# A change to a kernel

A Trainium2 kernel in Tile for eight cores. Each change is traced through the code before it is run; then its result is given, and at the end why.

## The inputs

From the reference program:

~~~python
kernel_name = 'mk_flamingo_gated_d2_seqx_r4_b9f3e1'
~~~

The reference program's inputs, by name, type and shape, before any split over the cores:

~~~text
x: bfloat16 [32, 112, 256]
ctx_512: bfloat16 [32, 375, 128]
g_xattn: bfloat16 [2]
g_ffn: bfloat16 [2]
L0_xattn_Wq: bfloat16 [256, 256]
L0_xattn_bq: bfloat16 [256]
L0_xattn_Wk: bfloat16 [128, 256]
L0_xattn_bk: bfloat16 [256]
L0_xattn_Wv: bfloat16 [128, 256]
L0_xattn_bv: bfloat16 [256]
L0_xattn_Wo: bfloat16 [256, 256]
L0_xattn_bo: bfloat16 [256]
L0_ffn_wf: bfloat16 [256, 256]
L0_ffn_uf: bfloat16 [256, 256]
L0_ffn_bf: bfloat16 [256]
L0_ffn_wi: bfloat16 [256, 256]
L0_ffn_ui: bfloat16 [256, 256]
L0_ffn_bi: bfloat16 [256]
L0_ffn_wc: bfloat16 [256, 256]
L0_ffn_uc: bfloat16 [256, 256]
L0_ffn_bc: bfloat16 [256]
L0_ffn_wo: bfloat16 [256, 256]
L0_ffn_uo: bfloat16 [256, 256]
L0_ffn_bo: bfloat16 [256]
L0_ffn_in_c: bfloat16 [256]
L1_xattn_Wq: bfloat16 [256, 1024]
L1_xattn_Wk: bfloat16 [128, 1024]
L1_xattn_Wv: bfloat16 [128, 1024]
L1_xattn_Wo: bfloat16 [1024, 256]
L1_xattn_bo: bfloat16 [256]
L1_ffn_centroids: bfloat16 [64, 256]
L1_ffn_expert_biases: bfloat16 [64]
L1_ffn_Ws_up: bfloat16 [256, 128]
L1_ffn_Ws_down: bfloat16 [128, 256]
L1_ffn_W_up: bfloat16 [64, 256, 128]
L1_ffn_W_down: bfloat16 [64, 128, 256]
~~~

## The kernel

This version passes the check below. Parts that the changes do not touch are left out, as marked.

~~~python
import bisect
import concourse.bass as bass
from concourse import mybir
from concourse.kernels.custom_comms.mesh import tile_mesh_allgather_device
BF = mybir.dt.bfloat16
F32 = mybir.dt.float32
ACT = mybir.ActivationFunctionType
OP = mybir.AluOpType
AX = mybir.AxisListType
LAT = {("PE", "ACT"): 200, ("PE", "DVE"): 220, ("ACT", "DVE"): 160, ("ACT", "PE"): 230, ("ACT", "ACT"): 170,
       ("DVE", "DVE"): 128, ("DVE", "PE"): 248, ("DVE", "ACT"): 170, ("PE", "PE"): 200}
ENG = ("PE", "ACT", "DVE", "POOL", "SP")
class _LazyAP:
    def __init__(self, base, chain):
        self.base, self.chain = base, chain
    def __getitem__(self, ix):
        return _LazyAP(self.base, self.chain + [("__getitem__", (ix,), {})])
    def rearrange(self, *a, **k):
        return _LazyAP(self.base, self.chain + [("rearrange", a, k)])
    def unsqueeze(self, *a, **k):
        return _LazyAP(self.base, self.chain + [("unsqueeze", a, k)])
    def to_broadcast(self, *a, **k):
        return _LazyAP(self.base, self.chain + [("to_broadcast", a, k)])
    def resolve(self, final=False):
        ap = self.base.ap(final)
        for nm, a, k in self.chain:
            ap = getattr(ap, nm)(*a, **k)
        return ap
class _Lazy(_LazyAP):
    def __init__(self, S, n, dt, hold):
        self.S, self.n, self.dt, self.hold = S, n, dt, hold
        self.base, self.chain = self, []
        self.place = None
        self.ops = []
    def ap(self, final):
        pl = self.place if final else (0 if self.n == 1 else 4)
        if pl < 4:
            ap = self.S.singles[pl][:, :]
        else:
            t = self.S.pairs[(pl - 4) // 2]
            ap = t[:, 0, :] if self.n == 1 else t[:, :, :]
        return ap.bitcast(self.dt) if self.dt != F32 else ap
class _Lane:
    def __init__(self):
        self.s, self.e = [], []
    def find(self, t, c):
        i = bisect.bisect_right(self.e, t)
        while i < len(self.s):
            if self.s[i] - t >= c:
                return t
            t = max(t, self.e[i])
            i += 1
        return t
    def add(self, t, c):
        i = bisect.bisect_right(self.s, t)
        self.s.insert(i, t)
        self.e.insert(i, t + c)
    def rm(self, t):
        i = bisect.bisect_right(self.s, t) - 1
        assert self.s[i] == t
        del self.s[i], self.e[i]
# ... lines 62 to 77 left out
def _elems(r):
    s = {r[3]}
    dims = r[5]
    for st, n in dims[:-1]:
        s = {x + st * i for x in s for i in range(n)}
    return s
def _mask(r):
    import numpy as np
    a = np.array([r[3]])
    for st, n in r[5][:-1]:
        a = (a[:, None] + st * np.arange(n)[None, :]).reshape(-1)
    return a
def _dense(r):
    size = r[4] - r[3]
    n = 1
    for st, k in r[5]:
        n *= k
    return n >= size
WINDOW, NEED = 2600, 2900
_MEMO = {}
LAST = []
# ... lines 99 to 116 left out
    def __init__(self, S, eng):
        self._S, self._eng = S, eng
    def __getattr__(self, name):
        def call(*a, **k):
            return self._S.record(self._eng, name, a, k)
        return call
class Sched:
# ... lines 124 to 133 left out
        self.ops = []
        self.floor = 0
        self.actfloor = 0
# ... lines 137 to 140 left out
        self.PE, self.V, self.A, self.G, self.SP = (_Proxy(self, e) for e in ("PE", "DVE", "ACT", "POOL", "SP"))
    def psum(self, n=1, dt=None, hold=False):
        L = _Lazy(self, n, dt or F32, hold)
        return L
    def _cost(self, eng, name, out, ins, kw):
# ... lines 146 to 153 left out
        if eng == "PE":
            r = kw.get("lhsT")
            if r is not None and r.partition_size() < 128 and "tile_position" in kw:
                n = n / 2
            return max(27, n / self.pef + 2)
        if eng == "ACT":
            return (52 if psrc else 93) + n / 1.2
        if eng == "DVE":
            if name in ("bn_stats", "max", "tensor_reduce"):
                n = 1
                for d in ins[0].shape[1:]:
                    n *= d
            md = 1
            if allbf:
                if psrc:
                    md = 2 if name in ("tensor_copy", "tensor_scalar", "tensor_scalar_mul") else 1
                elif name in ("tensor_copy", "tensor_scalar", "memset"):
                    md = 4
                elif name == "tensor_tensor":
                    md = 2
            if name == "memset":
# ... lines 175 to 177 left out
            return 68 + n / 0.96 / md
        if eng == "POOL":
            if name == "tensor_tensor" and n == 1:
                return 510
            return 30 + n * (0.86 if name in ("memset", "affine_select") else 2.0)
        return 60
    def mkop(self, eng, name, a, k):
        op = _Op()
        op.eng, op.calls = eng, [(eng, name, a, k)]
        lz, reads, writes, insr, out = [], [], [], [], None
        items = [("out" if i == 0 else "in", v) for i, v in enumerate(a)] + \
                [("out" if kk in ("out", "accum_out") else "in", v) for kk, v in k.items()]
        for role, v in items:
            if isinstance(v, _LazyAP):
                lz.append((v.base, role))
                ap = v.resolve()
            elif isinstance(v, bass.AP):
                ap = v
                if ap.space == bass.MemoryType.DRAM:
                    if ap.name.startswith("scr"):
                        (writes if role == "out" else reads).append((ap.name, 0, 1, 0, 1, None))
                else:
                    (writes if role == "out" else reads).append(_region(ap))
            else:
                continue
            if role == "out" and out is None:
                out = ap
            elif role == "in":
                insr.append(ap)
        op.reads, op.writes, op.lz = reads, writes, lz
        op.cost = self._cost(eng, name, out, insr, k)
        op.dma = None
        op.after = []
        if name == "dma_start":
            n = 1
            for d in out.shape:
                n *= d
            op.dma = max(60, n * 2 / 330.0)
            self.dmas.append(op)
            if len(self.dmas) > 8:
                op.after.append(sorted(self.dmas[:-1], key=lambda o: o.end)[-8] if False else self.dmas[-9])
        op.lat, op.alts, op.seq, op.floor = None, None, 0, 0
        return op
    def record(self, eng, name, a, k):
        op = self.mkop(eng, name, a, k)
        return self.push(op)
    def push(self, op):
        if self.grp is not None:
            g = self.grp
            if g[0] is None:
                g[0] = op
            else:
                o = g[0]
                assert o.eng == op.eng
                o.calls += op.calls
                o.cost += op.cost
                o.reads += op.reads
                o.writes += op.writes
                o.lz += op.lz
            return g[0]
        if self.cur is not None:
            self.cur.append(op)
        else:
            self.place_unit([op])
        return op
    def any_copy(self, out, in_):
        op = self.mkop("DVE", "tensor_copy", (out, in_), {})
        alt = self.mkop("ACT", "mul", (out, in_, 1.0), {})
        op.alts = [alt]
        return self.push(op)
    def any_addcol(self, out, in_, col, colf):
        op = self.mkop("DVE", "tensor_scalar", (out, in_, col, None, OP.add), {})
        alt = self.mkop("ACT", "activation", (out, in_, ACT.Identity), {"bias": colf})
        alt.cost += 92
        op.alts = [alt]
        return self.push(op)
    def any_scale(self, out, in_, c):
        op = self.mkop("DVE", "tensor_scalar", (out, in_, c, None, OP.mult), {})
        op.alts = [self.mkop("ACT", "mul", (out, in_, c), {})]
        return self.push(op)
    def func(self, eng, cost, fn, reads, writes, lat):
        op = _Op()
        op.eng, op.calls, op.cost = eng, [(None, fn, (), {})], cost
        op.reads, op.writes, op.lz = [_region(r) for r in reads], [_region(w) for w in writes], []
        op.lat, op.alts, op.after, op.dma, op.floor = lat, None, [], None, 0
        return self.push(op)
    class _Ctx:
        def __init__(s, enter, leave):
            s.enter, s.leave = enter, leave
        def __enter__(s):
            s.enter()
        def __exit__(s, *a):
            if a[0] is None:
                s.leave()
    def unit(self):
        def enter():
            assert self.cur is None
            self.cur = []
        def leave():
            ops, self.cur = self.cur, None
            self.place_unit(ops)
        return Sched._Ctx(enter, leave)
    def group(self):
        def enter():
            assert self.grp is None
            self.grp = [None]
        def leave():
            op, self.grp = self.grp[0], None
            self.push(op)
        return Sched._Ctx(enter, leave)
    def _lat(self, src, dst):
        if src.lat is not None:
            return src.lat
        return LAT.get((src.eng, dst), 0 if src.eng == dst and src.eng in ("SP", "POOL") and src.dma is None else 210)
    def _ready(self, op, eng, tmin):
        t = max(tmin, self.floor, op.floor)
        if eng == "ACT":
            t = max(t, self.actfloor)
        for o in op.after:
            t = max(t, o.end + self._lat(o, eng))
        for r in op.reads:
            for (w, o) in self.hist.get(r[0], ((), ()))[0]:
                tt = o.end + self._lat(o, eng)
                if tt > t and o is not op and _overlap(w, r):
                    t = tt
        for w in op.writes:
            h = self.hist.get(w[0])
            if h:
                for lst in h:
                    for (r, o) in lst:
                        tt = o.end + self._lat(o, eng)
                        if tt > t and o is not op and _overlap(w, r):
                            t = tt
        for L, role in op.lz:
            for o in L.ops:
                if o is op:
                    continue
                if o.eng == "PE" and eng == "PE":
                    t = max(t, o.end)
                elif o.eng != eng or eng != "PE":
                    rr = any(l is L and ro == "out" for l, ro in o.lz)
                    if rr or role == "out":
                        t = max(t, o.end + self._lat(o, eng))
        return t
    def _place_op(self, op, tmin, journal):
        best = None
        for v in [op] + (op.alts or []):
            r = self._ready(v, v.eng, tmin)
            st = self.lanes[v.eng].find(r, v.cost)
# ... lines 327 to 329 left out
        if v is not op:
            op_alt = op.alts
            for f in ("eng", "calls", "cost", "reads", "writes", "lz"):
                a, b = getattr(op, f), getattr(v, f)
# ... lines 334 to 337 left out
        op.end = st + op.cost
# ... lines 339 to 366 left out
    MARGIN = 260
    def _conflict(self, bank, s, e, hold):
        if self.hold_from[bank] is not None:
            if e > self.hold_from[bank]:
                return 1e12
        if hold:
            return max([b[1] + self.MARGIN for b in self.banks[bank] if b[1] + self.MARGIN > s], default=None)
        c = None
        for (bs, be) in self.banks[bank]:
            if bs - self.MARGIN < e and s < be + self.MARGIN:
                c = max(c or 0, be + self.MARGIN)
        return c
    def _banks_for(self, L):
        if L.hold:
            return [[b] for b in range(4)]
        return ([[b] for b in range(4)] if L.n == 1 else []) + [[4, 5], [6, 7]]
# ... lines 383 to 451 left out
    def _slack(self, ops):
        fl = [o for o in ops if o.lz]
        pe = [o for o in fl if o.eng == "PE"]
        ot = [o for o in fl if o.eng != "PE"]
        if not pe or not ot:
            return 0
        return min(o.start for o in ot) - max(o.end for o in pe) - 230
    def release(self, L):
        e = max(o.end for o in L.ops)
        for b in [L.place]:
            self.banks[b].append((self.hold_from[b], e))
            self.hold_from[b] = None
    def bulk(self, t, out, in_):
        f, self.floor = self.floor, t
        fl = out
        while len(fl.shape) > 2:
            fl = fl[:, 0]
        self.V.memset(fl[:, 0:1], 0.0)
        self.SP.dma_start(out=out, in_=in_)
        self.floor = f
    def keep_busy(self, t0, t1, lhsT, rhs):
        lane = self.lanes["PE"]
        work = sorted((o.start, o.cost, self._cols(o)) for o in self.ops if o.eng == "PE")
        import collections
        q, tot, i = collections.deque(), 0.0, 0
        added = []
        gaps = [(e, s) for e, s in zip(lane.e, lane.s[1:]) if s - e > 170 and e >= t0 and s <= t1]
        for e, s in gaps:
            while i < len(work) and work[i][0] < e:
                q.append(work[i])
                tot += work[i][2]
                i += 1
            while q and q[0][0] < e - WINDOW:
                tot -= q.popleft()[2]
            room = s - e - 110
            t = e + 30
            while room > 60 and tot < NEED:
                n = int(min(448, room * 1.9))
                op = self.mkop("PE", "matmul", (self.singles[3][:, 0:n],), dict(lhsT=lhsT, rhs=rhs[:, 0:n], start=True, stop=True))
                op.start = op.lane_t = t
                op.cost = n / 1.9
                op.end = t + op.cost
                op.seq = len(self.ops) + len(added)
                added.append(op)
                q.append((t, op.cost, n))
                tot += n
                t = op.end + 5
                room = s - t - 80
        print("fillers", len(added), sum(o.cost for o in added))
        self.ops += added
    def _cols(self, o):
        n = 0
        for _, nm, a, k in o.calls:
            x = a[0].resolve() if isinstance(a[0], _LazyAP) else a[0]
            m = 1
            for d in x.shape[1:]:
                m *= d
            l = k.get("lhsT")
            n += m * (l.partition_size() / 128.0 if l is not None else 1)
        return n
    def emit(self):
        for op in sorted(self.ops, key=lambda o: (o.start, o.seq)):
            for eng, name, a, k in op.calls:
                if eng is None:
                    name()
                    continue
                a = [v.resolve(True) if isinstance(v, _LazyAP) else v for v in a]
                k = {kk: v.resolve(True) if isinstance(v, _LazyAP) else v for kk, v in k.items()}
                getattr(self.real[eng], name)(*a, **k)
GROUPS = [list(range(8))]
NB = 4
Q = 112
PS = 14
KC = 125
D = 256
CD = 128
E = 64
PEF = 1.9
FILL_END = 95000
ER = 32
def input_shard_spec():
    return {}
def kernel(tc, ins, outs):
    nc = tc.nc
    ins = {k: v[tuple(slice(None) for _ in v.shape)] for k, v in ins.items()}
    out = outs[0]
    with tc.tile_pool(name="const", bufs=1) as const, \
            tc.tile_pool(name="ps", bufs=1, space=bass.MemoryType.PSUM) as ps:
        singles = [ps.tile([128, 512], F32, name=f"one{i}") for i in range(4)]
        pairs = [ps.tile([128, 2, 512], F32, name=f"two{i}") for i in range(2)]
        _build(tc, nc, ins, out, const, singles, pairs)
def _build(tc, nc, ins, out, const, singles, pairs):
    pid = nc.sync.partition_id()
    S = Sched(tc, singles, pairs)
    V, A, G, PE, SP = S.V, S.A, S.G, S.PE, S.SP
    S.pef = PEF
    S.banks[3].append((0, FILL_END))
    def tl(name, shape, dt=BF):
        return const.tile(shape, dt, name=name)[tuple(slice(None) for _ in shape)]
    def ring(name, shape, dt=BF, n=2):
        ts = [tl(f"{name}{i}", shape, dt) for i in range(n)]
        st = [0]
        def get():
            st[0] += 1
            return ts[(st[0] - 1) % n]
        return get
    x_sb = tl("x_sb", [Q, NB, D])
    c_sbw = tl("c_sb", [128, NB * 3 * CD])
    c_sb = c_sbw[:KC].rearrange("p (b c d) -> p b c d", b=NB, c=3)
    def load_batch(j):
        SP.dma_start(out=x_sb[:, j, :], in_=ins["x"][bass.ds(pid + 8 * j, 1)].rearrange("o q d -> (o q) d"))
        SP.dma_start(out=c_sb[:, j], in_=ins["ctx_512"][bass.ds(pid + 8 * j, 1)].rearrange("o (p c) d -> (o p) c d", c=3))
    def load2(name, cols, eng=SP, t=None):
        if t is None:
            t = tl(name, [128, 2, cols])
        eng.dma_start(out=t, in_=ins[name].rearrange("(c p) m -> p c m", p=128))
        return t
    def load1(name, cols, eng=SP):
        t = tl(name, [128, cols])
        eng.dma_start(out=t, in_=ins[name])
        return t
    def bcast_row(name, n, parts, eng=SP):
        t = tl("bc_" + name, [128, n])
        eng.dma_start(out=t[:parts], in_=ins[name].rearrange("(o n) -> o n", o=1).to_broadcast([parts, n]))
        return t
# ... lines 577 to 581 left out
    A.dma_start(out=bq, in_=ins["L0_xattn_bq"].rearrange("(c p) -> p c", p=128))
    bk = tl("bk0", [128, 2])
    bkf = tl("bkf", [128, 2], F32)
    A.dma_start(out=bk, in_=ins["L0_xattn_bk"].rearrange("(c p) -> p c", p=128))
# ... lines 586 to 588 left out
    SP.dma_start(out=bv, in_=ins["L0_xattn_bv"].rearrange("(c p) -> p c", p=128))
# ... lines 590 to 593 left out
    GN = ("wf", "uf", "wi", "ui", "wc", "uc", "wo", "uo")
# ... lines 595 to 598 left out
        SP.dma_start(out=brow[0:1, k, :], in_=ins["L0_ffn_" + nm].rearrange("(o n) -> o n", o=1))
    c0 = tl("c0", [128, 2])
    SP.dma_start(out=c0, in_=ins["L0_ffn_in_c"].rearrange("(c p) -> p c", p=128))
# ... lines 602 to 605 left out
    SP.dma_start(out=Wk1, in_=ins["L1_xattn_Wk"])
    SP.dma_start(out=Wv1, in_=ins["L1_xattn_Wv"])
# ... lines 608 to 611 left out
    SP.dma_start(out=Wo1, in_=ins["L1_xattn_Wo"].rearrange("(c p) m -> p c m", p=128))
    bo1B = bcast_row("L1_xattn_bo", 256, 128)
    ebB = bcast_row("L1_ffn_expert_biases", E, 128)
    cent = tl("cent", [E, D])
    SP.dma_start(out=cent, in_=ins["L1_ffn_centroids"])
    Wsu = tl("Wsu", [128, 2, 128])
    SP.dma_start(out=Wsu, in_=ins["L1_ffn_Ws_up"].rearrange("(p c) f -> p c f", c=2))
    Wsd = tl("Wsd", [128, 256])
    SP.dma_start(out=Wsd, in_=ins["L1_ffn_Ws_down"])
# ... lines 621 to 623 left out
    def wexp(lo, hi):
        if hi <= ER:
            return Wex[:, lo:hi]
        if hi <= ER + 8:
            return gn[:, lo - ER:hi - ER]
        return K1flat[:, lo - ER - 8:hi - ER - 8]
    def load_experts(t0, first, last):
        for lo in range(first, last, 4):
            hi = lo + 4
            t = wexp(lo, hi)
            t1 = t0 + (lo - first) * 800
            S.bulk(t1, t[:, :, 0:256].rearrange("p e (c f) -> p e c f", c=2),
                   ins["L1_ffn_W_up"][lo:hi].rearrange("e (p c) f -> p e c f", c=2))
            S.bulk(t1 + 1600, t[:, :, 256:512], ins["L1_ffn_W_down"][lo:hi].rearrange("e f d -> f e d"))
    ident = tl("ident", [128, 128])
    G.memset(ident, 1.0)
    G.affine_select(out=ident, in_=ident, compare_op=OP.is_equal, fill=0.0,
                    base=0, pattern=[[-1, 128]], channel_multiplier=1)
# ... lines 642 to 646 left out
    hs8 = tl("hs8", [128, 8], F32)
    V.tensor_reduce(hs8, iw, AX.X, OP.add)
    h2 = tl("h2", [128, 2], F32)
    V.tensor_reduce(h2, hs8.rearrange("p (a b) -> p b a", b=2), AX.X, OP.add)
    V.tensor_copy(hm, h2.unsqueeze(2).to_broadcast([128, 2, Q]))
    kone = tl("kone", [128, 48])
    V.memset(kone, 1.0)
    G.affine_select(out=kone, in_=kone, compare_op=OP.is_ge, fill=0.0, base=KC - 1,
                    pattern=[[0, 48]], channel_multiplier=-1)
# ... lines 656 to 660 left out
    V.tensor_copy(bkf, bk)
    tg = tl("tg", [128, 4], F32)
    A.activation(tg[:, 0:2], gx, ACT.Tanh)
    A.activation(tg[:, 2:4], gf, ACT.Tanh)
    va = [tl(f"va{i}", [128, 3, 16, 17]) for i in range(2)]
    at0 = [tl(f"at{i}", [128, 3, 16 * Q + 16]) for i in range(2)]
# ... lines 667 to 671 left out
    def layernorm(dst, src):
        st, mv, rs, ve = st_r(), mv_r(), rs_r(), ve_r()
        V.bn_stats(st, src)
        V.bn_aggr(mv, st)
        V.tensor_scalar(ve, mv[:, 1:2], 1e-5, None, OP.add)
        G.tensor_tensor(rs, ve, mhalf[:Q], OP.pow)
        V.tensor_scalar(dst, src, mv[:, 0:1], rs, OP.subtract, OP.mult)
    def transposes(src2):
        p = S.psum(dt=BF)
        with S.group():
            for c in range(2):
                PE.transpose(p[:, c * Q:(c + 1) * Q], src2(c), ident[:Q, :Q])
        return p[:, 0:2 * Q].rearrange("p (c q) -> p c q", c=2)
    xb = tl("xb", [Q, NB, D], F32)
    x1 = tl("x1", [Q, NB, D], F32)
    xch = tl("xch", [128, 8, 2 * Q])
    xn1T = [xch[:, j].rearrange("p (s c q) -> p s c q", s=8, c=2) for j in range(NB)]
    xk1T = tl("xk1T", [128, NB, 2, Q])
    rcv = [xch[:, 4 + j].rearrange("p (s c q) -> p s c q", s=8, c=2) for j in range(NB)]
    xn_r, xT_r, q0_r = ring("xn", [Q, D]), ring("xT", [128, 2, Q]), ring("q0", [128, 2, Q])
    qbd_r, k0_r, o0_r, oT0_r = ring("qbd", [128, 2, 2, Q]), ring("k0", [128, 2, 384]), ring("o0", [Q, 16, 16]), ring("oT0", [128, 2, Q])
    sum0 = tl("sum0", [Q, NB, 16], F32)
    rec0_r = ring("rec0", [Q, 16], F32)
    bvW = tl("bvW", [128, 2, 128])
    boF = tl("boF", [128, 256], F32)
    def out_bias():
        V.tensor_copy(bvW, bv.unsqueeze(2).to_broadcast([128, 2, 128]))
        with S.unit():
            pb = S.psum()
            with S.group():
                for k in range(2):
                    PE.matmul(pb[:, 0:256], lhsT=bvW[:, k, :], rhs=Wo[:, k, :], start=(k == 0), stop=(k == 1))
            V.tensor_tensor(boF, pb[:, 0:256], boB, OP.add)
    def l0_round(j):
        xn = xn_r()
        layernorm(xn, x_sb[:, j, :])
        with S.unit():
            p = S.psum(dt=BF)
            with S.group():
                for c in range(3):
                    PE.transpose(p[:, c * 128:c * 128 + KC], c_sb[:, j, c, :], ident[:KC, :KC])
            V.tensor_copy(cT[:, j, :, 0:KC], p[:, 0:384].rearrange("p (c k) -> p c k", c=3)[:, :, 0:KC])
        xT = xT_r()
        with S.unit():
            V_in = transposes(lambda c: xn[:, c * 128:(c + 1) * 128])
            V.tensor_copy(xT, V_in)
        k0 = k0_r()
        for m in range(2):
            with S.unit():
                pk = S.psum()
                PE.matmul(pk[:, 0:384], lhsT=Wk[:, m * 128:(m + 1) * 128], rhs=cT[:, j].rearrange("p c k -> p (c k)"),
                          start=True, stop=True)
                S.any_addcol(k0[:, m, :], pk[:, 0:384], bk[:, m:m + 1], bkf[:, m:m + 1])
        q0, qbd = q0_r(), qbd_r()
        with S.unit():
            pq = S.psum()
            with S.group():
                for m in range(2):
                    for k in range(2):
                        PE.matmul(pq[:, m * Q:(m + 1) * Q], lhsT=Wq[:, k, m * 128:(m + 1) * 128], rhs=xT[:, k, :],
                                  start=(k == 0), stop=(k == 1))
            V.tensor_tensor(q0, pq[:, 0:2 * Q].rearrange("p (m q) -> p m q", m=2),
                            bq.unsqueeze(2).to_broadcast([128, 2, Q]), OP.add)
        for m in range(2):
            V.tensor_tensor(qbd[:, m], q0[:, m, :].unsqueeze(1).to_broadcast([128, 2, Q]), hm, OP.mult)
        at = at0[j % 2]
        for c in range(3):
            for tp in range(2):
                with S.unit():
                    sc = S.psum(2)
                    with S.group():
                        for m in range(2):
                            for bk_ in range(2):
                                r = slice(32 * (2 * tp + bk_), 32 * (2 * tp + bk_) + 32)
                                PE.matmul(sc[:, bk_, m * 224:(m + 1) * 224], lhsT=k0[r, m, c * 128:(c + 1) * 128],
                                          rhs=qbd[r, m].rearrange("p h q -> p (h q)"), start=True, stop=True,
                                          tile_position=(32 * (2 * tp + bk_), 0))
                    A.activation(at[:, c, tp * 896:(tp + 1) * 896].rearrange("p (a b) -> p a b", a=2),
                                 sc[:, :, 0:448], ACT.Exp, scale=0.25)
        vaj = va[j % 2]
        for c in range(3):
            with S.unit():
                pv = S.psum()
                PE.matmul(pv[:, 0:256], lhsT=cT[:, j, c, :], rhs=Wv, start=True, stop=True)
                S.any_copy(vaj[:, c, :, 0:16], pv[:, 0:256].rearrange("p (h d) -> p h d", h=16))
        if j == 0:
            out_bias()
        V.scalar_tensor_tensor(xb[:, j, :], boF[:Q], tg[:Q, 0:1], x_sb[:, j, :], OP.mult, OP.add)
        o, rec = o0_r(), rec0_r()
        with S.unit():
            po = S.psum()
            for h0 in range(0, 16, 4):
                with S.group():
                    for h in range(h0, h0 + 4):
                        sl = ((h % 8) // 2) * 4 + (h // 8) * 2 + h % 2
                        for c in range(3):
                            PE.matmul(po[:, h * 17:(h + 1) * 17], lhsT=at[:, c, sl * Q:sl * Q + 128], rhs=vaj[:, c, h, :],
                                      start=(c == 0), stop=(c == 2))
            pov = po[:Q, 0:272].rearrange("p (h d) -> p h d", h=16)
            V.tensor_copy(sum0[:, j, :], pov[:, :, 16])
            V.reciprocal(rec, sum0[:, j, :])
            V.tensor_tensor(o, pov[:, :, 0:16], rec.unsqueeze(2).to_broadcast([Q, 16, 16]), OP.mult)
        of = o.rearrange("p h d -> p (h d)")
        oT = oT0_r()
        with S.unit():
            p = transposes(lambda c: of[:, c * 128:(c + 1) * 128])
            V.tensor_copy(oT, p)
        with S.unit():
            px = S.psum()
            with S.group():
                for k in range(2):
                    PE.matmul(px[:Q, 0:256], lhsT=oT[:, k, :], rhs=Wo[:, k, :], start=(k == 0), stop=(k == 1))
            V.scalar_tensor_tensor(x1[:, j, :], px[:Q, 0:256], tg[:Q, 0:1], xb[:, j, :], OP.mult, OP.add)
        xn1 = xn_r()
        layernorm(xn1, x1[:, j, :])
        with S.unit():
            p = S.psum(dt=BF)
            with S.group():
                for c in range(2):
                    PE.transpose(p[:, c * Q:(c + 1) * Q], xn1[:, c * 128:(c + 1) * 128], ident[:Q, :Q])
# ... lines 792 to 794 left out
        send(j, rcv[j].rearrange("p s c q -> p s (c q)"), xn1T[j].rearrange("p s c q -> p s (c q)"),
             [xn1T[j]], [rcv[j]], rearrange="R P S F -> S P R F")
    box = {}
    dall = tl("dall", [128, 2, 8, PS])
    def open_collective():
        def fn():
            box["cm"] = tc.collective(replica_groups=GROUPS, shared_outs=rcv + [dall], sems=5)
            box["cc"] = box["cm"].__enter__()
        S.func("POOL", 100, fn, [], [], 0)
    def send(i, dst, src, reads, writes, **kw):
        def fn():
            cc = box["cc"]
            inc = cc.remote_dma_broadcast_einops(dst, src, remote_sem=cc.sems[i], **kw)
            cc.wait_inc(cc.sems[i], inc, acquire=[writes[0]])
            if i == 4:
                box["cm"].__exit__(None, None, None)
        op = S.func("POOL", 130, fn, reads, writes, 1100)
        S.dma.add(S.dma.find(op.start, 900), 900)
    wT = {}
    def gate_weights():
        for nm, sc in (("wf", 0.5), ("wi", 0.5), ("wc", 1.0), ("uf", 0.25), ("ui", 0.25),
                       ("uc", 0.5), ("wo", 1.0), ("uo", 0.5)):
            t = tl("T_" + nm, [128, 2, 256])
            with S.unit():
                p = S.psum(dt=BF)
                pv = p[:, 0:512].rearrange("p (c m) -> p c m", c=2)
                with S.group():
                    for mc in range(2):
                        for ic in range(2):
                            PE.transpose(pv[:, ic, mc * 128:(mc + 1) * 128], gnat[nm][:, mc, ic * 128:(ic + 1) * 128], ident)
                S.any_scale(t, pv, sc)
            wT[nm] = t
        V.tensor_scalar(brow[0:1, 0:2, :], brow[0:1, 0:2, :], 0.5, None, OP.mult)
    d32_r, dbf_r = ring("d32", [128, 2, PS], F32), ring("dbf", [128, 2, PS])
    tt_r, sa_r, sb_r = ring("tt", [128, 6, PS], F32), ring("sa", [128, 2, PS], F32), ring("sb", [128, 2, PS], F32)
    state = [d32_r(), dbf_r()]
    def init_state():
        V.tensor_scalar(state[0], c0.unsqueeze(2).to_broadcast([128, 2, PS]), 2.0, None, OP.mult)
        V.tensor_copy(state[1], state[0])
    GATES = (("f", 0), ("i", 1), ("c", 2))
    def scan_round(j, half):
        z = S.psum(hold=True)
        zv = z[:, 0:6 * 4 * PS].rearrange("p (m s q) -> p m s q", m=6, s=4)
        with S.unit():
            first = True
            for nm, gi in GATES:
                for m in range(2):
                    o = zv[:, 2 * gi + m, :, :]
                    with S.group():
                        PE.matmul(o, lhsT=brow[:, gi, m * 128:(m + 1) * 128], rhs=e0[:, 0:4 * PS].rearrange("p (s q) -> p s q", s=4),
                                  start=first, stop=False, skip_group_check=True)
                        first = False
                        for k in range(2):
                            PE.matmul(o, lhsT=wT["w" + nm][:, k, m * 128:(m + 1) * 128], rhs=rcv[j][:, 4 * half:4 * half + 4, k, :],
                                      start=False, stop=False, skip_group_check=True)
        for s in range(4):
            d32, dbf = state
            with S.group():
                for k in range(2):
                    for nm, gi in GATES:
                        for m in range(2):
                            PE.matmul(zv[:, 2 * gi + m, s, :], lhsT=wT["u" + nm][:, k, m * 128:(m + 1) * 128], rhs=dbf[:, k, :],
                                      start=False, stop=(k == 1), skip_group_check=True)
            tt, a, b, n32, nbf = tt_r(), sa_r(), sb_r(), d32_r(), dbf_r()
            A.activation(tt, zv[:, :, s, :], ACT.Tanh)
            V.scalar_tensor_tensor(a, tt[:, 0:2], 1.0, d32, OP.add, OP.mult)
            V.scalar_tensor_tensor(b, tt[:, 2:4], 1.0, tt[:, 4:6], OP.add, OP.mult)
            V.scalar_tensor_tensor(nbf, a, 0.5, b, OP.mult, OP.add)
            V.scalar_tensor_tensor(n32, a, 0.5, b, OP.mult, OP.add)
            state[0], state[1] = n32, nbf
        S.release(z)
    V1 = tl("V1", [128, NB, 3, 16, 65])
    def l1_kv(b):
        for c in range(3):
            G.tensor_copy(V1[:, b, c, :, 64], kone[:, 0:16])
        for pr in range(8):
            with S.unit():
                pk = S.psum()
                PE.matmul(pk[:, 0:384], lhsT=Wk1[:, pr * 128:(pr + 1) * 128],
                          rhs=cT[:, b].rearrange("p c k -> p (c k)"), start=True, stop=True)
                S.any_copy(K1T[:, b, pr, :], pk[:, 0:384])
        for c in range(3):
            for hf in range(2):
                with S.unit():
                    pv = S.psum()
                    PE.matmul(pv, lhsT=cT[:, b, c, :], rhs=Wv1[:, hf * 512:(hf + 1) * 512], start=True, stop=True)
                    S.any_copy(V1[:, b, c, 8 * hf:8 * hf + 8, 0:64], pv.rearrange("p (h d) -> p h d", h=8))
    open_collective()
    l0_round(0)
# ... lines 884 to 893 left out
    with S.unit():
        p = S.psum(dt=BF)
        with S.group():
            for c in range(2):
                PE.transpose(p[:, c * 64:(c + 1) * 64], cent.rearrange("e (d c) -> e c d", c=2)[:, c, :], ident[:E, :E])
        V.tensor_copy(centT, p[:, 0:128].rearrange("p (c e) -> p c e", c=2))
    scan_end = max(o.end for o in S.ops if any(r[0] == dfin.name for r in o.writes))
    print("scan end", scan_end)
    x2 = xb
    xn2T = tl("xn2T", [128, 2, NB, Q])
    xb2 = x1
    Q1T = tl("Q1T", [128, NB, 8, Q])
    h_r = ring("h", [Q, D], F32)
    xn2_r = ring("xn2", [Q, D])
    cwT = tl("cwT", [E, NB, Q])
    xn3T = tl("xn3T", [128, 2, NB, Q])
    x3 = x2
    sum1 = tl("sum1", [Q, NB, 16], F32)
    rec1_r, o1_r, oT1_r = ring("rec1", [Q, 6], F32, 3), ring("o1", [Q, 16, 64]), ring("oT1", [128, 8, Q])
    sm1 = {n: ring(n, [Q, w], dt) for n, w, dt in (("bia", E, F32), ("th", E, F32), ("m8", 8, F32), ("rp", E, F32),
                                                  ("mk", E, F32), ("w2", E, F32), ("sm", 1, F32), ("rc", 1, F32), ("cw", E, BF))}
    def hstep(b):
        h = h_r()
        with S.unit():
            ph = S.psum()
            with S.group():
                PE.matmul(ph[:Q, 0:256], lhsT=e0[:, 0:Q], rhs=brow[:, 3, :], start=True, stop=False)
                for k in range(2):
                    PE.matmul(ph[:Q, 0:256], lhsT=xk1T[:, b, k, :], rhs=wT["wo"][:, k, :], start=False, stop=False)
            with S.group():
                for k in range(2):
                    PE.matmul(ph[:Q, 0:256], lhsT=dall[:, k].rearrange("p s q -> p (s q)"), rhs=wT["uo"][:, k, :], start=False, stop=(k == 1))
            A.activation(h, ph[:Q, 0:256], ACT.Tanh)
        V.scalar_tensor_tensor(x2[:, b, :], h, tg[:Q, 2:3], x1[:, b, :], OP.mult, OP.add)
        xn2 = xn2_r()
        layernorm(xn2, x2[:, b, :])
        with S.unit():
            p = transposes(lambda c: xn2[:, c * 128:(c + 1) * 128])
            V.tensor_copy(xn2T[:, :, b, :], p)
        for g in range(2):
            with S.unit():
                pq = S.psum()
                with S.group():
                    for i in range(4):
                        for k in range(2):
                            PE.matmul(pq[:, i * Q:(i + 1) * Q], lhsT=Wq1[:, k, (4 * g + i) * 128:(4 * g + i + 1) * 128],
                                      rhs=xn2T[:, k, b, :], start=(k == 0), stop=(k == 1))
                S.any_copy(Q1T[:, b, 4 * g:4 * g + 4].rearrange("p r q -> p (r q)"), pq[:, 0:448])
        V.scalar_tensor_tensor(xb2[:, b, :], bo1B[:Q], tg[:Q, 1:2], x2[:, b, :], OP.mult, OP.add)
    def attn(b):
        at = at0[b % 2]
        for g in range(2):
            for c in range(3):
                with S.unit():
                    sc = S.psum(2)
                    with S.group():
                        for pr in range(4):
                            for hh in range(2):
                                r = slice(64 * hh, 64 * hh + 64)
                                PE.matmul(sc[:, hh, pr * Q:(pr + 1) * Q], lhsT=K1T[r, b, 4 * g + pr, c * 128:(c + 1) * 128],
                                          rhs=Q1T[r, b, 4 * g + pr, :], start=True, stop=True,
                                          tile_position=(64 * hh, 0))
                    A.activation(at[:, c, g * 896:(g + 1) * 896].rearrange("p (a b) -> p a b", a=2),
                                 sc[:, :, 0:448], ACT.Exp, scale=0.125)
        o, oT = o1_r(), oT1_r()
        for h0, hn in ((0, 6), (6, 6), (12, 4)):
            with S.unit():
                po = S.psum()
                for i0 in range(0, hn, 2):
                    with S.group():
                        for i in range(i0, i0 + 2):
                            h = h0 + i
                            slot = (h // 8) * 8 + (h % 2) * 4 + (h % 8) // 2
                            for c in range(3):
                                PE.matmul(po[:, i * 65:(i + 1) * 65], lhsT=at[:, c, slot * Q:slot * Q + 128], rhs=V1[:, b, c, h, :],
                                          start=(c == 0), stop=(c == 2))
                pov = po[:Q, 0:hn * 65].rearrange("p (h d) -> p h d", h=hn)
                rec = rec1_r()
                V.tensor_copy(sum1[:, b, h0:h0 + hn], pov[:, :, 64])
                V.reciprocal(rec[:, 0:hn], sum1[:, b, h0:h0 + hn])
                V.tensor_tensor(o[:, h0:h0 + hn, :], pov[:, :, 0:64],
                                rec[:, 0:hn].unsqueeze(2).to_broadcast([Q, hn, 64]), OP.mult)
        of = o.rearrange("p h d -> p (h d)")
        with S.unit():
            p = S.psum(dt=BF)
            for c0_ in range(0, 8, 2):
                with S.group():
                    for c in range(c0_, c0_ + 2):
                        PE.transpose(p[:, c * Q:(c + 1) * Q], of[:, c * 128:(c + 1) * 128], ident[:Q, :Q])
            S.any_copy(oT, p[:, 0:8 * Q].rearrange("p (c q) -> p c q", c=8))
        with S.unit():
            px = S.psum()
            with S.group():
                for k in range(8):
                    PE.matmul(px[:Q, 0:256], lhsT=oT[:, k, :], rhs=Wo1[:, k, :], start=(k == 0), stop=(k == 7))
            V.scalar_tensor_tensor(x3[:, b, :], px[:Q, 0:256], tg[:Q, 1:2], xb2[:, b, :], OP.mult, OP.add)
        xn3 = xn_r()
        layernorm(xn3, x3[:, b, :])
        with S.unit():
            p = transposes(lambda c: xn3.rearrange("q (d c) -> q c d", c=2)[:, c, :])
            V.tensor_copy(xn3T[:, :, b, :], p)
        bia, th, m8, rp, mk, w2, sm, rc, cw = (sm1[n]() for n in ("bia", "th", "m8", "rp", "mk", "w2", "sm", "rc", "cw"))
        with S.unit():
            pa = S.psum()
            with S.group():
                for k in range(2):
                    PE.matmul(pa[:Q, 0:E], lhsT=xn3T[:, k, b, :], rhs=centT[:, k, :], start=(k == 0), stop=(k == 1))
            V.tensor_tensor(bia, pa[:Q, 0:E], ebB[:Q], OP.add)
            A.activation(th, pa[:Q, 0:E], ACT.Tanh, scale=0.5)
        V.max(m8, bia)
        V.match_replace(rp, m8, bia, -3.0e38)
        V.tensor_tensor(mk, rp, bia, OP.not_equal)
        V.scalar_tensor_tensor(w2, th, 1.0, mk, OP.add, OP.mult, accum_out=sm)
        V.tensor_scalar(sm, sm, 2e-8, None, OP.add)
        V.reciprocal(rc, sm)
        if b < 2:
            V.tensor_scalar(cw, w2, rc, 0.5, OP.mult, OP.mult)
        else:
            V.tensor_scalar(cw, w2, rc, None, OP.mult)
        with S.unit():
            p = S.psum(dt=BF)
            PE.transpose(p[:E, 0:Q], cw, ident[:Q, :Q])
            V.tensor_copy(cwT[:, b, :], p[:E, 0:Q])
    load_experts(30000, 0, ER + 8)
    l1_kv(0)
    S.floor = scan_end - 800
    hstep(0)
    hstep(1)
    attn(0)
    S.floor = 0
    l1_kv(1)
    S.floor = scan_end - 800
    attn(1)
    hstep(2)
    hstep(3)
    for b in (2, 3):
        S.floor = 0
        l1_kv(b)
        S.floor = scan_end - 800
        attn(b)
    S.floor = 0
    print("attention end", max(o.end for o in S.ops if o.eng == "ACT"))
    NG = 2 * Q
    def ring_of(ts):
        st = [0]
        def get():
            st[0] += 1
            return ts[(st[0] - 1) % len(ts)]
        return get
    wv = {nm: wT[nm].rearrange("p c m -> p (c m)")[:, 0:448] for nm in GN}
    hs_r, hw_r, u_r = (ring_of([wv[n] for n in ns]) for ns in (("wf", "uf", "wi"), ("ui", "wc", "uc"), ("wo", "uo")))
    cwB_r = ring_of([t.rearrange("p (e t) -> p e t", e=8) for t in (
        xch.rearrange("p a b -> p (a b)"), Wkv[:, 0:8 * NG], Wq1.rearrange("p c m -> p (c m)")[:, 0:8 * NG])])
    cwd = [nc.dram_tensor(f"scr_cw{g}", [E, NG], BF, kind="Internal") for g in range(2)]
    yT = c_sbw[:, 0:2 * 448].rearrange("p (g m t) -> p g m t", g=2, m=2)
    fin = x_sb
    allo = V1.rearrange("p b c h d -> p (b c h d)")[:Q, 0:8 * NB * D].rearrange("p (g r f) -> p g r f", g=2, r=8)
    def w_up(e, k):
        return Wsu[:, k, :] if e < 0 else wexp(e, e + 1)[:, 0, k * 128:(k + 1) * 128]
    def w_dn(e, m):
        return Wsd[:, m * 128:(m + 1) * 128] if e < 0 else wexp(e, e + 1)[:, 0, 256 + m * 128:256 + (m + 1) * 128]
    def moe(g):
        hs_g, hw_g, cwB_g = hs_r, hw_r, cwB_r
        if g == 1:
            flat = [t.rearrange("p c k -> p (c k)") for t in at0]
            hs_g = ring_of([flat[0][:, 448 * i:448 * (i + 1)] for i in range(6)])
            hw_g = ring_of([flat[0][:, 448 * i:448 * (i + 1)] for i in range(6, 12)])
            cwB_g = ring_of([flat[1][:, 1792 * i:1792 * (i + 1)].rearrange("p (e t) -> p e t", e=8) for i in range(3)])
        xr = xn3T[:, :, 2 * g:2 * g + 2, :].rearrange("p c b q -> p c (b q)")
        SP.dma_start(out=cwd[g][:, :], in_=cwT[:, 2 * g:2 * g + 2].rearrange("e b q -> e (b q)"))
        acc = S.psum(hold=True)
        cw = None
        for es in [(-1,)] + [(e, e + 1) for e in range(0, E, 2)]:
            n = len(es) * NG
            if es[0] >= 0 and es[0] % 8 == 0:
                cw = cwB_g()
                SP.dma_start(out=cw, in_=cwd[g][es[0]:es[0] + 8, :].rearrange("(o e) t -> o e t", o=1).to_broadcast([128, 8, NG]))
            h = hs_g()
            u = u_r() if g == 0 else h
            with S.unit():
                pu = S.psum()
                with S.group():
                    for i, e in enumerate(es):
                        for k in range(2):
                            PE.matmul(pu[:, i * NG:(i + 1) * NG], lhsT=w_up(e, k), rhs=xr[:, k, :], start=(k == 0), stop=(k == 1))
                if g == 0:
                    A.activation(h[:, 0:n], pu[:, 0:n], ACT.Tanh, scale=0.5)
                    V.scalar_tensor_tensor(u[:, 0:n], h[:, 0:n], 1.0, pu[:, 0:n], OP.add, OP.mult)
                else:
                    A.activation(h[:, 0:n], pu[:, 0:n], ACT.Silu)
            if es[0] >= 0:
                hw = hw_g()
                V.tensor_tensor(hw, u, cw[:, es[0] % 8:es[0] % 8 + 2, :].rearrange("p e t -> p (e t)"), OP.mult)
            elif g == 0:
                hw = hw_g()
                V.tensor_scalar(hw[:, 0:n], u[:, 0:n], 0.5, None, OP.mult)
            else:
                hw = h
            with S.unit():
                with S.group():
                    for i, e in enumerate(es):
                        for m in range(2):
                            PE.matmul(acc[:, m * NG:(m + 1) * NG], lhsT=w_dn(e, m), rhs=hw[:, i * NG:(i + 1) * NG],
                                      start=(e < 0 and m == 0), stop=(e == E - 1), skip_group_check=True)
        for m in range(2):
            V.tensor_scalar(yT[:, g, m], acc[:, m * NG:(m + 1) * NG], tg[:, 3:4], None, OP.mult)
        S.release(acc)
        for i in range(2):
            with S.unit():
                p = S.psum(dt=BF)
                with S.group():
                    for m in range(2):
                        PE.transpose(p[:Q, m * 128:(m + 1) * 128], yT[:, g, m, i * Q:(i + 1) * Q], ident)
                V.tensor_tensor(fin[:, 2 * g + i, :], p[:Q, 0:256], x3[:, 2 * g + i, :], OP.add)
        src = fin[:, 2 * g:2 * g + 2].rearrange("p b d -> p (b d)")
        S.func("POOL", 700, lambda: tile_mesh_allgather_device(tc, allo[:, g], src, "R p f -> S p R f", replica_groups=GROUPS),
               [src], [allo[:, g]], 3000)
        for i in range(2):
            j = 2 * g + i
            SP.dma_start(out=out[8 * j:8 * j + 8].rearrange("r q d -> q r d"), in_=allo[:, g, :, i * D:(i + 1) * D])
    load_experts(scan_end, ER + 8, E)
    moe(0)
    print("MoE 0 end", max(o.end for o in S.ops))
    S.actfloor = max(o.end for o in S.ops if o.eng == "ACT") + 1300
    moe(1)
    print("end", max(o.end for o in S.ops))
    S.keep_busy(7000, FILL_END - 500, ident, Wk1)
    ET = mybir.EngineType
    with tc.manual_schedule(engines={ET.PE, ET.Activation, ET.DVE, ET.Pool, ET.SP}):
        with nc.allow_non_contiguous_dma(reason="tiny columns"):
            S.emit()
~~~

## The check

Each version is built for the chip and then run in the instruction-level simulator with its race detector on. The run must end, and the outputs must be finite and agree with the reference within bounds. A version can fail by a data race, a semaphore race, a deadlock, NaN or inf, wrong values, a read of memory that it has not written, or a refusal by the build. The simulator fills memory that was never written with NaN and refuses most reads of bytes that still belong to an earlier tile. Tile gives a tile its slot at its first write; tiles of one tag take their slots in the order in which the code first writes them, while other ready work may be reordered; a deadlock over slots is found when the kernel is built. The race detector takes semaphore waits and drains, with what follows from them, as order. Queue order serves between TensorE's matmuls and transposes, except in the row-tile case below; on another engine it does not order a compute instruction's write after an earlier compute instruction's read, whatever the distance. It also counts as data races, when nothing orders them, two engines on one PSUM bank and 32-partition quadrant, reads included; two matmuls from different row tiles of one tiling mode into one bank and quadrant; and two Pool instructions in which different Q7 cores both read or both write the same 16 partitions, the cores being counted from each operand's start partition. A wait on an engine's compute instruction covers its earlier compute instructions. Most reads of SBUF or PSUM bytes last written under another tensor's name are refused, padding included.

## Change 1, to the kernel above

~~~diff
--- before.py
+++ after.py
@@ -240,10 +240,11 @@
         else:
             self.place_unit([op])
         return op
-    def any_copy(self, out, in_):
+    def any_copy(self, out, in_, pool=False):
         op = self.mkop("DVE", "tensor_copy", (out, in_), {})
-        alt = self.mkop("ACT", "mul", (out, in_, 1.0), {})
-        op.alts = [alt]
+        op.alts = [self.mkop("ACT", "mul", (out, in_, 1.0), {})]
+        if pool:
+            op.alts.append(self.mkop("POOL", "tensor_copy", (out, in_), {}))
         return self.push(op)
     def any_addcol(self, out, in_, col, colf):
         op = self.mkop("DVE", "tensor_scalar", (out, in_, col, None, OP.add), {})
@@ -756,7 +757,7 @@
                 S.any_copy(vaj[:, c, :, 0:16], pv[:, 0:256].rearrange("p (h d) -> p h d", h=16))
         if j == 0:
             out_bias()
-        V.scalar_tensor_tensor(xb[:, j, :], boF[:Q], tg[:Q, 0:1], x_sb[:, j, :], OP.mult, OP.add)
+        G.scalar_tensor_tensor(xb[:, j, :], boF[:Q], tg[:Q, 0:1], x_sb[:, j, :], OP.mult, OP.add)
         o, rec = o0_r(), rec0_r()
         with S.unit():
             po = S.psum()
@@ -933,13 +934,13 @@
         for g in range(2):
             with S.unit():
                 pq = S.psum()
-                with S.group():
-                    for i in range(4):
+                for i in range(4):
+                    with S.group():
                         for k in range(2):
                             PE.matmul(pq[:, i * Q:(i + 1) * Q], lhsT=Wq1[:, k, (4 * g + i) * 128:(4 * g + i + 1) * 128],
                                       rhs=xn2T[:, k, b, :], start=(k == 0), stop=(k == 1))
                 S.any_copy(Q1T[:, b, 4 * g:4 * g + 4].rearrange("p r q -> p (r q)"), pq[:, 0:448])
-        V.scalar_tensor_tensor(xb2[:, b, :], bo1B[:Q], tg[:Q, 1:2], x2[:, b, :], OP.mult, OP.add)
+        G.scalar_tensor_tensor(xb2[:, b, :], bo1B[:Q], tg[:Q, 1:2], x2[:, b, :], OP.mult, OP.add)
     def attn(b):
         at = at0[b % 2]
         for g in range(2):
@@ -983,7 +984,7 @@
             S.any_copy(oT, p[:, 0:8 * Q].rearrange("p (c q) -> p c q", c=8))
         with S.unit():
             px = S.psum()
-            with S.group():
+            if True:
                 for k in range(8):
                     PE.matmul(px[:Q, 0:256], lhsT=oT[:, k, :], rhs=Wo1[:, k, :], start=(k == 0), stop=(k == 7))
             V.scalar_tensor_tensor(x3[:, b, :], px[:Q, 0:256], tg[:Q, 1:2], xb2[:, b, :], OP.mult, OP.add)
@@ -1006,10 +1007,7 @@
         V.scalar_tensor_tensor(w2, th, 1.0, mk, OP.add, OP.mult, accum_out=sm)
         V.tensor_scalar(sm, sm, 2e-8, None, OP.add)
         V.reciprocal(rc, sm)
-        if b < 2:
-            V.tensor_scalar(cw, w2, rc, 0.5, OP.mult, OP.mult)
-        else:
-            V.tensor_scalar(cw, w2, rc, None, OP.mult)
+        V.tensor_scalar(cw, w2, rc, None, OP.mult)
         with S.unit():
             p = S.psum(dt=BF)
             PE.transpose(p[:E, 0:Q], cw, ident[:Q, :Q])
@@ -1045,6 +1043,8 @@
     cwB_r = ring_of([t.rearrange("p (e t) -> p e t", e=8) for t in (
         xch.rearrange("p a b -> p (a b)"), Wkv[:, 0:8 * NG], Wq1.rearrange("p c m -> p (c m)")[:, 0:8 * NG])])
     cwd = [nc.dram_tensor(f"scr_cw{g}", [E, NG], BF, kind="Internal") for g in range(2)]
+    cwdh = nc.dram_tensor("scr_cwh", [E, NG], BF, kind="Internal")
+    cwTh = tl("cwTh", [E, 2, Q])
     yT = c_sbw[:, 0:2 * 448].rearrange("p (g m t) -> p g m t", g=2, m=2)
     fin = x_sb
     allo = V1.rearrange("p b c h d -> p (b c h d)")[:Q, 0:8 * NB * D].rearrange("p (g r f) -> p g r f", g=2, r=8)
@@ -1061,36 +1061,44 @@
             cwB_g = ring_of([flat[1][:, 1792 * i:1792 * (i + 1)].rearrange("p (e t) -> p e t", e=8) for i in range(3)])
         xr = xn3T[:, :, 2 * g:2 * g + 2, :].rearrange("p c b q -> p c (b q)")
         SP.dma_start(out=cwd[g][:, :], in_=cwT[:, 2 * g:2 * g + 2].rearrange("e b q -> e (b q)"))
+        if g == 0:
+            V.tensor_scalar(cwTh, cwT[:, 0:2], 0.5, None, OP.mult)
+            SP.dma_start(out=cwdh[:, :], in_=cwTh.rearrange("e b q -> e (b q)"))
         acc = S.psum(hold=True)
         cw = None
         for es in [(-1,)] + [(e, e + 1) for e in range(0, E, 2)]:
             n = len(es) * NG
             if es[0] >= 0 and es[0] % 8 == 0:
                 cw = cwB_g()
-                SP.dma_start(out=cw, in_=cwd[g][es[0]:es[0] + 8, :].rearrange("(o e) t -> o e t", o=1).to_broadcast([128, 8, NG]))
+                tanh_form = g == 0 and box.get("t", 0) < last_exp - 1500
+                SP.dma_start(out=cw, in_=(cwdh if tanh_form else cwd[g])[es[0]:es[0] + 8, :].rearrange("(o e) t -> o e t", o=1).to_broadcast([128, 8, NG]))
             h = hs_g()
-            u = u_r() if g == 0 else h
+            if es[0] < 0:
+                tanh_form = g == 0 and box.get("t", 0) < last_exp - 1500
+            u = u_r() if tanh_form else h
             with S.unit():
                 pu = S.psum()
-                with S.group():
+                if True:
                     for i, e in enumerate(es):
                         for k in range(2):
                             PE.matmul(pu[:, i * NG:(i + 1) * NG], lhsT=w_up(e, k), rhs=xr[:, k, :], start=(k == 0), stop=(k == 1))
-                if g == 0:
-                    A.activation(h[:, 0:n], pu[:, 0:n], ACT.Tanh, scale=0.5)
+                if tanh_form:
+                    op = A.activation(h[:, 0:n], pu[:, 0:n], ACT.Tanh, scale=0.5)
                     V.scalar_tensor_tensor(u[:, 0:n], h[:, 0:n], 1.0, pu[:, 0:n], OP.add, OP.mult)
                 else:
-                    A.activation(h[:, 0:n], pu[:, 0:n], ACT.Silu)
+                    op = A.activation(h[:, 0:n], pu[:, 0:n], ACT.Silu)
+                    op.floor = last_exp + 1300
+            box["t"] = op.start
             if es[0] >= 0:
                 hw = hw_g()
                 V.tensor_tensor(hw, u, cw[:, es[0] % 8:es[0] % 8 + 2, :].rearrange("p e t -> p (e t)"), OP.mult)
-            elif g == 0:
+            elif tanh_form:
                 hw = hw_g()
                 V.tensor_scalar(hw[:, 0:n], u[:, 0:n], 0.5, None, OP.mult)
             else:
                 hw = h
             with S.unit():
-                with S.group():
+                if True:
                     for i, e in enumerate(es):
                         for m in range(2):
                             PE.matmul(acc[:, m * NG:(m + 1) * NG], lhsT=w_dn(e, m), rhs=hw[:, i * NG:(i + 1) * NG],
@@ -1112,9 +1120,10 @@
             j = 2 * g + i
             SP.dma_start(out=out[8 * j:8 * j + 8].rearrange("r q d -> q r d"), in_=allo[:, g, :, i * D:(i + 1) * D])
     load_experts(scan_end, ER + 8, E)
+    last_exp = max(o.end for o in S.ops if o.eng == "ACT" and o.calls[0][1] == "activation" and ACT.Exp in o.calls[0][2])
+    print("last exp", last_exp)
     moe(0)
     print("MoE 0 end", max(o.end for o in S.ops))
-    S.actfloor = max(o.end for o in S.ops if o.eng == "ACT") + 1300
     moe(1)
     print("end", max(o.end for o in S.ops))
     S.keep_busy(7000, FILL_END - 500, ident, Wk1)
~~~

### Trace

1. The diff in order.
 - `any_copy` gains `pool=False`, and the ACT alternative is built inline.
 - `l0_round`: the write of `xb[:, j, :]` (from `boF`, `tg`, `x_sb`) moves from V to G.
 - `hstep`: the group around the `pq` matmuls now covers one `i` at a time. The write of `xb2[:, b, :]` moves from V to G.
 - `attn`: the group around the eight `px` matmuls goes, and `cw` is no longer halved for `b < 2`.
 - New DRAM tensor `scr_cwh` [64, 224] and SBUF tile `cwTh` [64, 2, 112] bf16.
 - `moe`: `cwTh` and its store are added for g = 0. `tanh_form` is chosen per batch of eight experts, Silu gets `op.floor`, `box["t"]` is written, and the `pu` and `acc` groups are removed.
 - `last_exp` is computed before `moe(0)`, and the `S.actfloor` assignment is removed.

2. `any_copy`. Does a Pool alternative reach PSUM? It is appended only under `if pool:`, and every printed caller passes two arguments, for example `S.any_copy(k, ...)`-style calls such as `S.any_copy(oT, p[...])`. The alternative is never made.

3. Pool `scalar_tensor_tensor`. Operands of the first: `xb` fp32, `boF[:Q]` fp32, `tg[:Q, 0:1]` fp32, `x_sb[:, j, :]` bf16. All come from `tl`, so all are in SBUF; none is PSUM. `boF` is made by V in `out_bias()`, called at j = 0 before the G line. The second reads `bo1B`, `tg`, `x2` and writes `x1`; again all SBUF. The Trainium skill gives no list that excludes this operation on GpSimd, so its legality at the build is a residual uncertainty rather than a finding.

4. Do the two moved writes race? They go through `record`, so `reads` and `writes` enter the same `_ready` scan of `hist`, and emission is in start order. Readers of `xb` are the V operation `x1 = px * tg + xb`; readers of `xb2` are the V operation for `x3`. Those are cross-engine edges that Tile covers with semaphores. Neighbours on Pool are `rs` by `OP.pow` in `layernorm`, the `kone` copies and the sends. Each of the new operands starts at partition 0 with 112 rows, so core k serves rows 16k to 16k+15 in all of them; no partition is handled by two cores. In `hstep` the sequence is V writes x2[b] and reads x1[b], then G reads x2[b] and writes x1[b]: RAW and WAR between V and Pool, both over named regions.

5. Can Pool's blocking wait in `send` close a cycle with the new Pool work? `send(j)` needs `xn1T[j]`, which needs `x1[j]`, which needs G's `xb[j]`. G's `xb[j]` starts before those dependents and is therefore emitted before `send(j)`. A G operation for j+1 emitted after `send(j)` waits only for the peers' send j, which on each core depends on earlier instructions of the same order. Nothing waits backwards.

6. Ungrouped PSUM matmuls. Can the accumulation order break when eight separate operations replace one? In `_ready`, `if o.eng == "PE" and eng == "PE": t = max(t, o.end)` puts each matmul on the same lazy tile after all former ones, each costing at least 27. For `px`: k = 0 start, k = 3 accumulate, k = 7 stop, in that order. Other tiles' matmuls may fall between; they use other banks by `_conflict`. The internals of `place_unit` are left out, but units with several PE operations already exist (`ph` has two groups, `po` several).

7. `pu`: order is (i0,k0 start), (i0,k1), (i1,k0 start), (i1,k1). The second start clears the bank's bits only after the first sum is finished, and no more matmuls add to those columns. This is safe. `pq` with i = 0..3 is the same.

8. `acc`: es = (-1) gives m = 0 with `start=True`, then m = 1 without it on cleared bits, which overwrites columns 224 to 447. Then e = 0, 1 up to 62, 63 add, with stop at e = 63. Could m = 1 precede m = 0? The same `o.end` rule closes that. `hold` keeps other tiles off the bank, since `_conflict` returns 1e12 past `hold_from`.

9. Fillers from `keep_busy` write `singles[3]` with start. More gaps may appear between ungrouped matmuls, but gaps must have `s <= t1` = 94500, and `S.banks[3].append((0, FILL_END))` keeps bank 3 free of other tiles until 95000.

10. Scale factors. `cwT` now holds w2/sm with no half for all b. For g = 0 in tanh form: (tanh(x/2)+1)·x is 2·silu(x), multiplied by `cwTh` = 0.5·cw: silu·cw. In Silu form: silu·cw from `cwd[0]`. For g = 1: silu·cw from `cwd[1]`, as before. Halving in bf16 is exact apart from tiny values.

11. Can form and weight disagree inside a batch? `tanh_form` is set only at `es[0] < 0` and at `es[0] % 8 == 0`, in the latter case on the line before the `cw` load. For es = (0,1), (2,3), (4,5), (6,7) one value holds; (8,9) sets a new one; the last batch is 56 to 63. At es = -1 of g = 0, `box.get("t", 0)` gives 0, so the tanh form is taken and `hw` is halved with 0.5. For g = 1 it is always False, and `hw = h` at es = -1.

12. Is `op.start` set when read? `box["t"] = op.start` follows the `with S.unit()`, whose leave places the operations. `op.floor` is set while the operation is still in `cur`, hence before placement, and `_ready` takes `op.floor`. `record` returns `push`, which returns the operation. `last_exp` is a closure name assigned in `_build` before `moe(0)`.

13. `ACT.Exp in o.calls[0][2]`: the attention call passes `ACT.Exp` as a positional third argument, so the tuple contains it; the generator is non-empty. `func` entries have None as the name and Pool as engine, so they drop out.

14. `scr_cwh`: the name starts with "scr", so `mkop` enters the store and the loads in the operations' `writes` and `reads`, which the scan of `hist` covers. The store of all 64 rows precedes the first load, which reads rows 0 to 7. `cwTh` is fully written, both b, from `cwT[:, 0:2]` made by `attn(0)` and `attn(1)`, before the DMA. It adds 448 bytes per partition; the total cannot be formed.

15. Removed `actfloor`. Does anything rely on it for order? `moe(1)` reuses `at0`, last read by PE in `attn(2)` and `attn(3)`. Those reads are in `hist`, so h, hw and cw writes there wait for them. The floor only kept Silu after Exp and Tanh, which concerns table loads, not data. In g = 0 a switch to Silu sets u = h; `hw` comes from another ring of three, and ring reuse is tracked by region.

16. Weighing. No step ends in a fault. The riskiest new access is the per-batch choice of `cwdh` or `cwd[g]` against the tanh or Silu form; it is closed by setting `tanh_form` directly before the load and nowhere else within eight experts. The remaining doubt is the build's view of Pool `scalar_tensor_tensor` and the unseen space total. Forecast: the version passes.

Verdict before the run: it passes the check (chance of passing: 82 in 100).

### Result

The version was refused by the build.

~~~text
ValueError: I-367: Engine Pool is invalid for TensorScalarPtr instruction. Must be DVE. A scalar_tensor_tensor runs only on the Vector engine (DVE), and the compiler refuses the program. Use nc.vector.scalar_tensor_tensor
~~~

## Trying a fix

The build names engine Pool, instruction TensorScalarPtr and `scalar_tensor_tensor`, and accepts only DVE. `G` is the Pool proxy, which `emit` forwards to the real engine by name. Change 1 turned two Vector calls into `G.scalar_tensor_tensor`: the write of `xb[:, j, :]` in `l0_round` and the write of `xb2[:, b, :]` in `hstep`. The message prints no line; `l0_round(0)` likely supplies the first of them, and the other has the same fault. Step 3 left this legality open without finding the fault. A repair has to put both multiply-and-add operations on DVE. A split on Pool, a multiply by `tg[:Q, 0:1]` or `tg[:Q, 1:2]` and then an addition, would be a larger change. So only these two lines go back to `V`. The new MoE forms, the ungrouped matmuls and the `any_copy` option stay; no printed caller sets `pool`.

~~~diff
--- before.py
+++ after.py
@@ -758,5 +758,5 @@
         if j == 0:
             out_bias()
-        G.scalar_tensor_tensor(xb[:, j, :], boF[:Q], tg[:Q, 0:1], x_sb[:, j, :], OP.mult, OP.add)
+        V.scalar_tensor_tensor(xb[:, j, :], boF[:Q], tg[:Q, 0:1], x_sb[:, j, :], OP.mult, OP.add)
         o, rec = o0_r(), rec0_r()
         with S.unit():
@@ -941,5 +941,5 @@
                                       rhs=xn2T[:, k, b, :], start=(k == 0), stop=(k == 1))
                 S.any_copy(Q1T[:, b, 4 * g:4 * g + 4].rearrange("p r q -> p (r q)"), pq[:, 0:448])
-        G.scalar_tensor_tensor(xb2[:, b, :], bo1B[:Q], tg[:Q, 1:2], x2[:, b, :], OP.mult, OP.add)
+        V.scalar_tensor_tensor(xb2[:, b, :], bo1B[:Q], tg[:Q, 1:2], x2[:, b, :], OP.mult, OP.add)
     def attn(b):
         at = at0[b % 2]
~~~

Both refused calls return to the engine that ran them in the passing kernel, with the same operands, so no printed Pool `scalar_tensor_tensor` remains. The patch adds no buffer or count. What remains untested is the rest of change 1: `cwTh` adds 448 bytes per partition to an unknown total, and the ungrouped matmuls pass through the left-out `place_unit`. The scale factors and the region tracking agree, so a pass is likely. Chance of passing: 82 in 100.

The patched version passed the check.

The run confirms that with both writes back on `V` the build accepts the version and the check passes; it was not run on a chip. The patch cures the fault and gives up both moves to Pool. "A repair has to put both multiply-and-add operations on DVE" is too strong: the fused instruction must run there, but `V` could scale the bias beforehand and leave Pool an addition.

## Why change 1 failed

The rule that decides the case comes from the build's message: a fused `scalar_tensor_tensor` is a Vector instruction, wherever its operands lie. Having all operands in SBUF meets the separate rule that Pool cannot reach PSUM and settles nothing about the opcode. Before the change both lines stood under `V`, which protected them.

On a chip. The build refuses this version, so no program exists and nothing reaches a chip.

The trace in hindsight. Step 3 went wrong. It checked that all operands are in SBUF, then called legality on Pool "a residual uncertainty rather than a finding", and step 16 named it again as a remaining doubt but still forecast a pass. An open question about the opcode was treated as near permission. The printed kernel gave a warning: before the change every printed `scalar_tensor_tensor` is issued by `V`, while `G` gets only `memset`, `affine_select`, `tensor_copy` and `tensor_tensor`. That does not prove the rule, but no printed passing line vouched for the new pairing, so it deserved more weight than a forecast of 82 gave it.

Step 5 rests on a false premise, a "blocking wait in `send`". `cc.wait_inc(cc.sems[i], inc, acquire=[writes[0]])` does not set `block_collective`, so it executes nothing and itself holds no engine; this core's later accesses to `rcv[j]` or `dall` wait for the count. Step 2 puts `S.any_copy(k, ...)` in code marks, though no such line is printed; its conclusion stands. Step 13 says that `func` entries "have None as the name". In `op.eng, op.calls, op.cost = eng, [(None, fn, (), {})], cost` the None stands in the engine slot and `fn` in the name slot; these entries drop out because `o.eng` is "POOL" and `fn` is not "activation", so the conclusion stands. The patched version passed with the rest of the change in place, and no second fault showed.

To carry over. When a change moves an instruction to Pool, check that Pool accepts that instruction as well as that its operands avoid PSUM. A `scalar_tensor_tensor` must stay on the Vector engine; that a kernel already runs `tensor_tensor` on Pool does not vouch for the fused form.
